# A change to a kernel

A Trainium2 kernel in raw Bass. Each change is traced through the code before it is run; then its result is given, and at the end why.

## The inputs

From the reference program:

~~~python
kernel_name = 'mk_vit_tower_d1_tok_img4096_r4_0de3b4'
~~~

The reference program's inputs, by name, type and shape:

~~~text
x: float32 [64, 128, 64, 2]
L0_tok_log_dt: float32 [128]
L0_tok_B: float32 [128, 64, 2]
L0_tok_inv_A_real: float32 [128, 64]
L0_tok_A_imag: float32 [128, 64]
L0_attn_wq: float32 [1024, 1024]
L0_attn_wk: float32 [256, 1024]
L0_attn_wv: float32 [256, 1024]
L0_attn_wo: float32 [1024, 1024]
L0_ffn_W_base: float32 [1024, 1024]
L0_ffn_b_base: float32 [1024]
L0_ffn_lora_A: float32 [16, 8, 1024]
L0_ffn_lora_B: float32 [16, 1024, 8]
L0_ffn_router_W: float32 [16, 1024]
L0_ffn_router_b: float32 [16]
L0_ffn_domain_prior: float32 [16]
L0_ffn_active: int32 [4]
~~~

## The kernel

This version passes the check below. Parts that the changes do not touch are left out, as marked.

~~~python
import math
from contextlib import ExitStack
import concourse.bass as bass
import numpy as np
from concourse import mybir
P = 128
ALU = mybir.AluOpType
ACT = mybir.ActivationFunctionType
AX_X = mybir.AxisListType.X
F32 = mybir.dt.float32
F16 = mybir.dt.float16
I32 = mybir.dt.int32
CB, T, NS, D = 64, 128, 64, 1024
L0 = 256
L1 = D // L0
CH = 8
NCH = T // CH
HQ, HKV, HD = 32, 8, 32
GR = HQ // HKV
KC = D // P
NQKV = (HQ + 2 * HKV) * HD
NQ, NO = NQKV // P, D // P
NE, NA, R = 16, 4, 8
AR = NA * R + NA
ROUND = 12582912.0
TURN = 6.2831850
XS = 512.0
LSHIFT = 2.0 ** -20
EPS = 1e-5
NEG = -3e38
SCALING = 2.0
C_ID, C_Q, C_L0, C_MASK, C_COS, C_SIN, C_E = 0, 128, 129, 385, 513, 545, 577
C_DR = C_E + 1
C_OWN = C_DR + R
C_ONE = C_OWN + 1
C_ALL = C_ONE + 1
def constants():
# ... lines 38 to 41 left out
    c[:, C_MASK:C_MASK + T] = np.where(np.arange(T)[None, :] <= np.arange(T)[:, None], 0.0, NEG)
    inv = (1.0 / np.float32(10000.0) ** (np.arange(0, HD, 2, dtype=np.float32) / HD)).astype(np.float32)
    ang = (np.arange(T, dtype=np.float32)[:, None] * inv[None, :]).astype(np.float32)
    cos, sin = np.cos(ang.astype(np.float64)), np.sin(ang.astype(np.float64))
    c[:, C_COS:C_COS + HD] = np.concatenate([cos, cos], 1).astype(np.float32) * LSHIFT
    c[:, C_SIN:C_SIN + HD] = np.concatenate([-sin, sin], 1).astype(np.float32) * LSHIFT
    c[0:NE, C_E] = np.arange(NE)
    c[:, C_DR:C_DR + R] = (np.arange(P)[:, None] % R) == np.arange(R)[None, :]
# ... lines 50 to 52 left out
def token_kernel(nc, sem, x, log_dt, b_re_im, inv_a, a_imag, const, ident, w, tok_h):
    with ExitStack() as ctx:
        def sb(name, shape, dt=F32):
            return ctx.enter_context(nc.sbuf_tensor(name, shape, dt))
        def pb(name, shape, dt=F32):
            return ctx.enter_context(nc.psum_tensor(name, shape, dt))
# ... lines 59 to 77 left out
        NT = 2 * L1 + 2
# ... lines 79 to 91 left out
        kout = ctx.enter_context(nc.sbuf_tensor("kout", [P, 2, 4, 2, L0], F32, side="right"))
# ... lines 93 to 103 left out
        s_tt = sem("tables_turned")
        s_tev = sem("tables_copied")
        s_tabc = sem("chunk_tables")
        s_swap = sem("x_swapped")
# ... lines 108 to 112 left out
        s_sin = sem("sine_ready")
        s_v = sem("v_ready")
        s_c2 = sem("second_c_copied")
        s_z1 = sem("z_first")
        s_z2 = sem("z_second")
        s_z = sem("z_ready")
        s_kp = sem("k_in_psum")
        s_part = sem("maxima_of_parts")
        s_kev = sem("k_copied")
        x_v = x.rearrange("c (j e) n r -> e c j (n r)", e=2)
        out_v = tok_h.rearrange("c h (q e l) -> e c h q l", e=2, l=L0)
        def chunks(eng, body):
            body(-1, 1)
            body(0, 0)
            body(1, 1)
            with eng.Fori(1, NCH // 2 - 2) as pair:
                body(pair * 2, 0)
                body(pair * 2 + 1, 1)
            for ch in range(NCH - 4, NCH):
                body(ch, ch % 2)
        def exists(ch):
            return not isinstance(ch, int) or 0 <= ch < NCH
        def by_step(c):
            return c.unsqueeze(2).to_broadcast([P, CH, L1, CB])
        def by_column(row, r):
            return tabc[:, r, row:row + L1].rearrange("p m h -> p h m").unsqueeze(3).to_broadcast([P, CH, L1, CB])
        block = ctx.enter_context(nc.Block())
        @block.sync
        def _(sp):
            sp.dma_start(const[:, :], ident).then_inc(s_tabin, 16)
            sp.dma_start(ldt[:, :], log_dt.rearrange("(h a) -> h a", a=1)).then_inc(s_tabin, 16)
            sp.dma_start(iar[:, :], inv_a).then_inc(s_tabin, 16)
            sp.dma_start(aim[:, :], a_imag).then_inc(s_tabin, 16)
            sp.dma_start(bri[:, :, :], b_re_im).then_inc(s_tabin, 16)
            def load_x(ch, r):
                for e in range(2):
                    sp.dma_start(xc[e * CB:(e + 1) * CB, r],
                                 x_v[e, :, bass.ds(ch * (CH // 2), CH // 2), :]).then_inc(s_xin[r], 16)
            load_x(0, 0)
            load_x(1, 1)
            at = 0
            for name in ("wq", "wk", "wv"):
                n = w[name].shape[0] // P
                sp.dma_start(w["raw_a"][:, at:at + n], w[name].rearrange("(i p) k -> p i k", p=P)).then_inc(w["qkv_in"], 16)
                at += n
            for h in range(HQ):
                at = h // 16 * 512 + h % GR * P + h // GR % 4 * HD
                sp.dma_start(w["raw_b"][:, :, at:at + HD],
                             w["wo"].rearrange("(i p) k -> p i k", p=P)[:, :, h * HD:(h + 1) * HD]).then_inc(w["wo_in"], 16)
            def body(ch, r):
                if not exists(ch):
                    return
                if exists(ch + 2):
                    sp.wait_ge(s_ct, ch + 1)
                    load_x(ch + 2, r)
                for g in range(CH // 4):
                    sp.wait_ge(s_kev, ch * CH + g * 4 + 4)
                    for e in range(2):
                        sp.dma_start(out_v[e, :, bass.ds(ch * CH + g * 4, 4)],
                                     kout[e * CB:(e + 1) * CB, g % 2]).then_inc(s_kst[g % 2], 16)
            chunks(sp, body)
        @block.gpsimd
        def _(pool):
            def swap(ch, r):
                pool.wait_ge(s_xin[r], (ch - r) * 16 + 32)
                if exists(ch - 2):
                    pool.wait_ge(s_ct, ch - 1)
                for a in range(2):
                    ins = nc.gpsimd.tensor_tensor(xs[:, r, :, :, a], xc[:, r, :, :, 1 - a],
                                                  const[:, C_ONE:C_ONE + 1].unsqueeze(1).to_broadcast([P, CH // 2, NS]), ALU.mult)
                ins.then_inc(s_swap, 1)
            def body(ch, r):
                if not exists(ch):
                    pool.wait_ge(s_tabin, 80)
                    swap(0, 0)
                    swap(1, 1)
                if not exists(ch + 1):
                    return
                nxt = 1 - r
                pool.wait_ge(s_c2, ch + 2)
                pool.wait_ge(s_tabc, ch + 2)
                if exists(ch):
                    pool.wait_ge(s_z, ch + 1)
                nc.gpsimd.tensor_tensor(z2[:, :], by_step(c2[:, :, :]), by_column(L1, nxt), ALU.mult).then_inc(s_z2, 1)
                pool.wait_ge(s_z2, ch + 2)
                pool.wait_ge(s_z1, ch + 2)
                nc.gpsimd.tensor_tensor(z[:, nxt], z[:, nxt], z2[:, :], ALU.add).then_inc(s_z, 1)
                if exists(ch) and exists(ch + 2):
                    swap(ch + 2, r)
# ... lines 202 to 206 left out
        def _(act):
            def step(ins):
                ins.then_inc(s_at, 1)
# ... lines 210 to 221 left out
            for i in range(2):
                nc.scalar.activation(tab[:, i * half:(i + 1) * half, :],
                                     tps[i][:, :, :, :].rearrange("p r a b -> p (r a b)")[:, 0:half * P]
                                     .rearrange("p (a b) -> p a b", b=P), ACT.Copy).then_inc(s_tev, 1)
            def body(ch, r):
                def decay(nxt):
                    act.wait_ge(s_tabc, ch + 2)
                    if exists(ch - 1):
                        act.wait_ge(s_kp, ch * CH)
                    for h in range(CH):
                        ins = nc.scalar.activation(v[:, nxt, h], const[:, C_L0:C_L0 + L0], ACT.Exp,
                                                   scale=tabc[:, nxt, NT - 2, h:h + 1])
                    ins.then_inc(s_e, 1)
                def sine(nxt):
                    act.wait_ge(s_f, ch + 2)
                    nc.scalar.activation(u[:, nxt], u[:, nxt], ACT.Sin, scale=TURN).then_inc(s_sin, 1)
                def copies(h0, h1):
                    for h in range(h0, h1):
                        act.wait_ge(s_kp, ch * CH + h + 1)
                        if h % 4 == 0 and (not isinstance(ch, int) or ch >= 1):
                            act.wait_ge(s_kst[h // 4 % 2], ch * 32)
                        nc.scalar.activation(kout[:, h // 4 % 2, h % 4], kps[h % 4][:, :, :], ACT.Copy).then_inc(s_kev, 1)
                parts = (decay, sine) if r else (sine, decay)
                if exists(ch + 1):
                    act.wait_ge(s_ct, ch + 2)
                    if exists(ch):
                        act.wait_ge(s_z2, ch + 1)
                    nc.scalar.activation(c2[:, :, :], ct2[:, 1 - r], ACT.Copy).then_inc(s_c2, 1)
                    parts[0](1 - r)
                if exists(ch):
                    copies(0, 3)
                if exists(ch + 1):
                    parts[1](1 - r)
                if exists(ch):
                    copies(3, CH)
            chunks(act, body)
        @block.vector
        def _(dve):
            n = [0]
            def step(ins):
                n[0] += 1
                ins.then_inc(s_dt, 1)
                dve.wait_ge(s_dt, n[0])
            V = nc.vector
            TS, TT, STT = V.tensor_scalar, V.tensor_tensor, V.scalar_tensor_tensor
# ... lines 267 to 311 left out
            step(TT(mix[:, 1], g0i, wim[:, :], ALU.mult))
            step(TT(gre[:, 1:L1], mix[:, 0], mix[:, 1], ALU.subtract))
            step(TT(mix[:, 2], g0r, wim[:, :], ALU.mult))
            step(TT(mix[:, 3], g0i, wre[:, :], ALU.mult))
            step(TT(gim[:, 1:L1], mix[:, 2], mix[:, 3], ALU.add))
            step(V.tensor_copy(tab_c[:, 0, 0:L1], gre[:, :]))
            step(TS(tab_c[:, 1, 0:L1], gre[:, :], -1.0, None, ALU.mult))
            step(TS(tab_c[:, 0, L1:2 * L1], gim[:, :], -1.0, None, ALU.mult))
            step(TS(tab_c[:, 1, L1:2 * L1], gim[:, :], -1.0, None, ALU.mult))
            step(V.tensor_copy(tab_c[:, 0, NT - 2], re[:, :]))
            step(V.tensor_copy(tab_c[:, 1, NT - 2], re[:, :]))
            V.tensor_copy(tab_c[:, 1, NT - 1], tab_c[:, 0, NT - 1]).then_inc(s_tabh, 1)
            dve.wait_ge(s_tev, 2)
            def body(ch, r):
                nxt = 1 - r
                if exists(ch + 1):
                    if exists(ch - 1):
                        dve.wait_ge(s_e, ch)
                        dve.wait_ge(s_z2, ch)
                    V.tensor_copy(tabc[:, nxt], tab[:, :, bass.ds((ch + 1) * CH, CH)]).then_inc(s_tabc, 1)
                    dve.wait_ge(s_tabc, ch + 2)
                    for h in range(CH):
                        ins = TS(u[:, nxt, h], const[:, C_L0:C_L0 + L0], tabc[:, nxt, NT - 1, h:h + 1],
                                 const[:, C_Q:C_Q + 1], ALU.mult, ALU.add)
                    ins.then_inc(s_u, 1)
                    dve.wait_ge(s_u, ch + 2)
                    TS(k[:, :], u[:, nxt], ROUND, -ROUND, ALU.add, ALU.add).then_inc(s_k, 1)
                    dve.wait_ge(s_k, ch + 2)
                    TT(u[:, nxt], u[:, nxt], k[:, :], ALU.subtract).then_inc(s_f, 1)
                if exists(ch):
                    dve.wait_ge(s_e, ch + 1)
                    dve.wait_ge(s_sin, ch + 1)
                    TT(v[:, r], v[:, r], u[:, r], ALU.mult).then_inc(s_v, 1)
                if exists(ch + 1):
                    dve.wait_ge(s_ct, ch + 2)
                    if exists(ch - 1):
                        dve.wait_ge(s_kp, ch * CH)
                    TT(z[:, nxt], by_step(ct1[:, nxt]), by_column(0, nxt), ALU.mult).then_inc(s_z1, 1)
                if exists(ch):
                    for i, (raw, come, all_in) in enumerate(((w["raw_a"], w["qkv_in"], 48), (w["raw_b"], w["wo_in"], 16 * HQ))):
                        if not isinstance(ch, int) or ch < 2:
                            dve.wait_ge(come, all_in)
                        n_part = raw.shape[1] * D // NCH
                        V.tensor_reduce(part_max[:, i, bass.ds(ch, 1)],
                                        raw[:, :, :].rearrange("p i k -> p (i k)")[:, bass.ds(ch * n_part, n_part)],
                                        AX_X, ALU.max, apply_absolute_value=True).then_inc(s_part, 1)
            chunks(dve, body)
            dve.wait_ge(s_part, 2 * NCH)
            for i in range(2):
                V.tensor_reduce(w["mx"][:, i:i + 1], part_max[:, i], AX_X, ALU.max).then_inc(w["s_mx"], 1)
        @block.tensor
        def _(pe):
            idt = const[:, C_ID:C_ID + P]
            pe.wait_ge(s_tabh, 1)
            for i in range(NT):
                half = NT // 2
                ps = tps[i // half][:, :, :, :].rearrange("p r a b -> p (r a b)")
                ins = nc.tensor.transpose(ps[:, i % half * P:(i % half + 1) * P], tab_h[:, i], idt)
                if i % half == half - 1:
                    ins.then_inc(s_tt, 1)
            pe.wait_ge(s_tev, 2)
            def turn_c(ch, r):
                pe.wait_ge(s_swap, ch + 1)
                if exists(ch - 2):
                    pe.wait_ge(s_z1, ch - 1)
                    pe.wait_ge(s_c2, ch - 1)
                for j in range(CH // 2):
                    for src, dst in ((xc, ct1), (xs, ct2)):
                        ins = nc.tensor.transpose(dst[:, r, 2 * j:2 * j + 2].rearrange("p a b -> p (a b)"),
                                                  src[:, r, j], idt)
                ins.then_inc(s_ct, 1)
            def body(ch, r):
                if exists(ch):
                    pe.wait_ge(s_z, ch + 1)
                    pe.wait_ge(s_v, ch + 1)
                    for h in range(CH):
                        if h >= 4 or exists(ch - 1):
                            pe.wait_ge(s_kev, ch * CH + (h - 3))
                        for q in range(2):
                            ins = nc.tensor.matmul(kps[h % 4][:, q], z[:, r, h, 2 * q:2 * q + 2].rearrange("p a b -> p (a b)"),
                                                   v[:, r, h], start=True, stop=True)
                        ins.then_inc(s_kp, 1)
                    if exists(ch + 2):
                        turn_c(ch + 2, r)
                else:
                    turn_c(0, 0)
                    turn_c(1, 1)
            chunks(pe, body)
S_QKV, S_O, S_B, S_AR, S_LB, U_SC, U_O, U_B, U_AR, U_L, P_QKV, P_O, P_B, P_AR, P_LB, N_SCALES = range(16)
def prepare_weights(nc, sem, w, keep):
    with ExitStack() as ctx:
        def sb(name, shape, dt=F32):
            return ctx.enter_context(nc.sbuf_tensor(name, shape, dt))
        def pb(name, shape, dt=F32):
            return ctx.enter_context(nc.psum_tensor(name, shape, dt))
        const, id16, scal, minus_half = keep["const"], keep["id16"], keep["scal"], keep["minus_half"]
        raw_a, raw_b = w["raw_a"], w["raw_b"]
        spare = keep["b_lo"][:, :, :].rearrange("p c n -> p (c n)").bitcast(F32).rearrange("p (i n) -> p i n", i=4)
        la, rw, lbt = spare[:, 0], spare[0:NE, 1], spare[:, 2]
# ... lines 411 to 423 left out
        ps_p = pb("ps_p", [P, 2, NA])
        s_in = [w["qkv_in"], w["wo_in"], sem("w_base_loaded"), sem("lora_b_loaded")]
        s_small = sem("small_weights_loaded")
        s_hot = sem("one_hots_step")
# ... lines 428 to 440 left out
        for i in range(NQ):
            for a in range(2):
                jobs.append((raw_a, i, a, "qkv"))
        for i in range(NO):
            for a in range(2):
                jobs.append((raw_b, i, a, "o"))
        for i in range(NO):
            for a in range(2):
                jobs.append((raw_a, i, a, "b"))
        TENSOR = {"qkv": 0, "o": 1, "b": 2}
        J_HOT, J_AR, J_LB, J_PICK, J_END = 14, 16, 2 * NQ, 2 * NQ + 6, 2 * NQ + 2 * NO
        block = ctx.enter_context(nc.Block())
        @block.sync
        def _(sp):
# ... lines 455 to 462 left out
            for c in range(KC):
                sp.dma_start(lb[:, c], w["lora_b"][:, c * P:(c + 1) * P, :].rearrange("e o r -> o e r")).then_inc(s_in[3], 16)
            half = NO // 2
            for i in range(2):
                sp.wait_ge(s_wt, 2 * half * (i + 1))
                sp.dma_start(raw_a[:, i * half:(i + 1) * half],
                             w["wb"][i * half * P:(i + 1) * half * P].rearrange("(i p) k -> p i k", p=P)).then_inc(s_in[2], 16)
        @block.gpsimd
        def _(pool):
            nc.gpsimd.memset(minus_half[:, :], -0.5)
            nc.gpsimd.memset(keep["shift"][:, :], LSHIFT).then_inc(s_cst, 1)
            pool.wait_ge(s_lmx, 1)
            nc.gpsimd.partition_all_reduce(mxa[:, 2:3], mx[:, 2:3], P, bass.bass_isa.ReduceOp.max).then_inc(s_all, 1)
            pool.wait_ge(s_lmx, 3)
            nc.gpsimd.partition_all_reduce(mxa[:, 3:5], mx[:, 3:5], P, bass.bass_isa.ReduceOp.max).then_inc(s_all, 1)
        @block.scalar
        def _(act):
            nc.scalar.activation(id16[:, :], const[:, C_ID:C_ID + P], ACT.Copy).then_inc(s_cst, 1)
            def high(j):
                raw, i, a, name = jobs[j]
                if i == 0 and a == 0:
                    act.wait_ge(s_scal[TENSOR[name]], 1)
                act.wait_ge(s_wt, j + 1)
                nc.scalar.activation(keep[name + "_hi"][:, 4 * a:4 * a + 4, i * P:(i + 1) * P], ring[j % 4][:, :, :],
                                     ACT.Copy, scale=scal[:, S_QKV + TENSOR[name]:S_QKV + TENSOR[name] + 1]).then_inc(s_whi, 1)
            for j in range(J_LB):
                high(j)
# ... lines 490 to 504 left out
        def _(dve):
            V = nc.vector
            TS, TT, STT = V.tensor_scalar, V.tensor_tensor, V.scalar_tensor_tensor
            n = [0]
            k = [0]
            def scale_step(ins):
                n[0] += 1
                ins.then_inc(s_sc, 1)
                dve.wait_ge(s_sc, n[0])
            def hot_step(ins):
                k[0] += 1
                ins.then_inc(s_hot, 1)
                dve.wait_ge(s_hot, k[0])
            def absmax(col, src):
                V.tensor_reduce(mx[:, col:col + 1], src, mybir.AxisListType.XY, ALU.max,
                                apply_absolute_value=True).then_inc(s_lmx, 1)
            def powers(c0, c1):
                m, p, s = mxa[:, c0:c1], scal[:, P_QKV + c0:P_QKV + c1], scal[:, c0:c1]
                scale_step(TS(m, m, 2.0 ** -20, None, ALU.max))
                scale_step(TS(p.bitcast(I32), m.bitcast(I32), 0x7F800000, None, ALU.bitwise_and))
                scale_step(TS(s.bitcast(I32), p.bitcast(I32), -1.0, float((127 + 14 + 127) << 23), ALU.mult, ALU.add))
            def col(i):
                return scal[:, i:i + 1]
            def low(j):
                raw, i, a, name = jobs[j]
                dve.wait_ge(s_whi, j + 1)
                cut = (slice(None), slice(4 * a, 4 * a + 4), slice(i * P, (i + 1) * P))
                STT(keep[name + "_lo"][cut], ring[j % 4][:, :, :], col(S_QKV + TENSOR[name]), keep[name + "_hi"][cut],
                    ALU.mult, ALU.subtract).then_inc(s_wlo, 1)
            dve.wait_ge(s_all, 1)
            powers(0, 1)
            scale_step(TT(col(U_SC), col(P_QKV), col(P_QKV), ALU.mult))
            TS(col(U_SC), col(U_SC), -1.0 / math.sqrt(HD) / 64.0, None, ALU.mult).then_inc(s_scal[0], 1)
            for j in range(J_HOT):
                low(j)
# ... lines 540 to 549 left out
            for j in range(J_HOT, 2 * NQ):
                low(j)
            powers(1, 2)
            STT(col(U_O), col(P_QKV), 2.0 ** -17, col(P_O), ALU.mult, ALU.mult).then_inc(s_scal[1], 1)
            dve.wait_ge(s_ps, 1)
            TS(prs[:, :], ps_p[:, 0], 1e-12, None, ALU.add).then_inc(s_pr, 1)
            for j in range(2 * NQ, J_LB + 2):
                low(j)
            dve.wait_ge(s_in[2], 32)
            absmax(2, raw_a[:, 0:NO, :])
            for j in range(J_LB + 2, J_PICK):
                low(j)
            dve.wait_ge(s_ps, 3)
            absmax(3, ps_ar[:, :, :])
            absmax(4, ps_b[:, :, :])
            for j in range(J_PICK, J_END):
                low(j)
            dve.wait_ge(s_all, 3)
            powers(2, 3)
            TS(col(U_B), col(P_B), 2.0 ** -14 / XS, None, ALU.mult).then_inc(s_scal[2], 1)
            powers(3, 5)
            scale_step(TS(col(U_AR), col(P_AR), 2.0 ** -14 / XS, None, ALU.mult))
            STT(col(U_L), col(P_AR), SCALING * 2.0 ** -17, col(P_LB), ALU.mult, ALU.mult).then_inc(s_scal[3], 1)
            dve.wait_ge(s_pr, 2)
            TT(keep["lp"][:, :], prs[:, :], ps_p[:, 1], ALU.add)
            dve.wait_ge(s_lbt, 4)
            for i in (1, 3):
                rows = slice(32 * i, 32 * i + 32)
                STT(keep["lbs"][rows, :], ps_b[rows].rearrange("p a b -> p (a b)"), scal[rows, S_LB:S_LB + 1],
                    keep["lbs"][rows, :], ALU.mult, ALU.subtract)
            STT(keep["ar_lo"][:, :, :], ps_ar[:, :, :], col(S_AR), keep["ar_hi"][:, :, :], ALU.mult, ALU.subtract)
            for j in range(J_END, len(jobs)):
                low(j)
        @block.tensor
        def _(pe):
            idt = const[:, C_ID:C_ID + P]
            def turn(j):
                raw, i, a, name = jobs[j]
                if i == 0 and a == 0:
                    pe.wait_ge(s_in[TENSOR[name]], {"qkv": 48, "o": 16 * HQ, "b": 32}[name])
                if j >= 4:
                    pe.wait_ge(s_wlo, j - 3)
                for c in range(4):
                    ins = nc.tensor.transpose(ring[j % 4][:, c], raw[:, i, (4 * a + c) * P:(4 * a + c + 1) * P], idt)
                ins.then_inc(s_wt, 1)
            for j in range(J_AR):
                turn(j)
            pe.wait_ge(s_sel, 1)
            for i in range(2):
                ins = nc.tensor.matmul(ps_p[:, i], prw[:, i], hot[:, :], start=True, stop=True)
            ins.then_inc(s_ps, 1)
            for c in range(KC):
                turn(J_AR + c)
                nc.tensor.matmul(ps_ar[:, c, 0:NA * R], la[:, c * P:(c + 1) * P],
                                 sel[:, 0].rearrange("p a r -> p (a r)"), start=True, stop=True)
                ins = nc.tensor.matmul(ps_ar[:, c, NA * R:AR], rw[:, c * P:(c + 1) * P], hot[:, :], start=True, stop=True)
            ins.then_inc(s_ps, 1)
            pe.wait_ge(s_in[3], 16 * KC)
            for c in range(KC):
                ins = nc.tensor.transpose(ps_b[:, c // 4, c % 4 * P:(c % 4 + 1) * P], lb[:, c].rearrange("p e r -> p (e r)"), idt)
            ins.then_inc(s_lbt, 1)
            for j in range(J_LB, J_PICK):
                turn(j)
            pe.wait_ge(s_lbt, 2)
            for i in range(2):
                ins = nc.tensor.matmul(ps_b[:, i], sel[:, :, :, :].rearrange("p i a r -> p (i a r)"),
                                       lbt[:, i * 512:(i + 1) * 512], start=True, stop=True)
            ins.then_inc(s_ps, 1)
            for j in range(J_PICK, len(jobs)):
                turn(j)
def tower(nc, sem, tok_h, keep, out):
    with ExitStack() as ctx:
        def sb(name, shape, dt=F32):
            return ctx.enter_context(nc.sbuf_tensor(name, shape, dt))
        def pb(name, shape, dt=F32):
            return ctx.enter_context(nc.psum_tensor(name, shape, dt))
        const, id16, scal, minus_half, shift = (keep[k] for k in ("const", "id16", "scal", "minus_half", "shift"))
        hin = sb("hin", [P, D])
        stats1 = sb("stats1", [P, 2, 6])
# ... lines 629 to 633 left out
        xt_lo = sb("xt_lo", [P, KC, P], F16)
        rope_a = sb("rope_a", [P, 2, 16, HD])
        rope_b = sb("rope_b", [P, 2, 16, HD])
        heads = sb("heads", [P, 5, 8, P], F16)
        stack = sb("stack", [P, 5, 8, P], F16)
        v_next = sb("v_next", [P, HKV * HD])
        v_cur = sb("v_cur", [P, HKV * HD])
        marks = sb("marks", [P, 4])
        masked = sb("masked", [P, 2, GR, T])
        negmax = sb("negmax", [P, 2, GR])
        probs = sb("probs", [P, 2, GR, T])
        sums = sb("sums", [P, 2, GR])
        rsum = sb("rsum", [P, 2, GR])
        probs_t = sb("probs_t", [P, 4, GR * T])
        at_hi = sb("at_hi", [P, 2, GR, T], F16)
        at_lo = sb("at_lo", [P, 2, GR, T], F16)
        hres = sb("hres", [P, D])
        r = sb("r", [P, D])
# ... lines 652 to 666 left out
        zt = sb("zt", [P, P], F16)
        score = [pb(f"score{i}", [P, GR, T]) for i in range(2)]
        turned = pb("turned", [P, GR, T])
        pv = pb("pv", [P, GR, T])
        bank_a = [pb(f"bank_a{i}", [P, 512]) for i in range(2)]
        bank_b = [pb(f"bank_b{i}", [P, 512]) for i in range(2)]
        s_score = sem("scores")
        s_turn = sem("probs_turned")
# ... lines 675 to 685 left out
        s_exp = sem("probs_ready")
        s_tev = sem("turned_probs_copied")
        s_ahi = sem("attention_high")
        s_vev = sem("v_copied")
        s_hhi = sem("heads_high")
# ... lines 691 to 693 left out
        s_lexp = sem("router_exp")
        s_zev = sem("turned_z_copied")
        s_max = sem("maxima_ready")
        s_rec = sem("sums_inverted")
        s_alo = sem("attention_low")
        s_rope = sem("rope_products")
        s_heads = sem("heads_ready")
# ... lines 701 to 714 left out
        s_rope2 = sem("rope_added")
        s_v = sem("v_taken")
        s_rstd1 = sem("rstd1")
        s_rstd2 = sem("rstd2")
# ... lines 719 to 722 left out
        MADE = {"k": 1, 0: 2, 1: 3, 2: 4, 3: 5}
        TURNED = {0: 1, 1: 2, "k": 3, 2: 4, 3: 5}
        def turns(eng, turn):
            for b in range(-2, 3):
                turn(b, b >= 0, b >= -1, True, b >= 1, b >= 2)
            with eng.Fori(3, CB - 2) as b:
                turn(b, True, True, True, True, True)
            for b in range(CB - 2, CB + 2):
                turn(b, b < CB, b < CB - 1, False, b <= CB, True)
        def some(n):
            return not isinstance(n, int) or n > 0
        def await_(eng, s, n):
            if some(n):
                eng.wait_ge(s, n)
        block = ctx.enter_context(nc.Block())
        @block.sync
        def _(sp):
            def turn(b, attention, qkv, norm, rest, finish):
                if norm:
                    await_(sp, s_xn, b + 2)
                    sp.dma_start(hin[:, :], tok_h[bass.ds(b + 2, 1)].rearrange("o t k -> (o t) k")).then_inc(s_hin, 16)
                if finish:
                    sp.wait_ge(s_lev, (b - 1) * 2)
                    sp.dma_start(out[bass.ds(b - 2, 1)].rearrange("o t k -> (o t) k"), r[:, :]).then_inc(s_out, 16)
                if attention:
                    await_(sp, s_wev, b * 2)
                    sp.dma_start(hres[:, :], tok_h[bass.ds(b, 1)].rearrange("o t k -> (o t) k")).then_inc(s_hres, 16)
            turns(sp, turn)
            sp.wait_ge(s_out, CB * 16)
        @block.gpsimd
        def _(pool):
            def turn(b, attention, qkv, norm, rest, finish):
                def normalise(u):
                    pool.wait_ge(s_rec, b * 8 + (u + 1))
                    pool.wait_ge(s_exp, b * 8 + (u + 1))
                    p = probs[:, u % 2]
                    nc.gpsimd.tensor_tensor(p, p, rsum[:, u % 2].unsqueeze(2).to_broadcast([P, GR, T]),
                                            ALU.mult).then_inc(s_norm, 1)
                def rope(j):
                    n, a, hs = b + 1, j % 2, 8 if j == 0 else 16
                    pool.wait_ge(s_rope, n * 3 + (j + 1))
                    nc.gpsimd.tensor_tensor(rope_a[:, a, 0:hs], rope_a[:, a, 0:hs], rope_b[:, a, 0:hs],
                                            ALU.add).then_inc(s_rope2, 1)
                if attention:
                    normalise(0)
                if norm:
                    pool.wait_ge(s_bn1, (b + 2) * 4 + 4)
                    nc.gpsimd.tensor_tensor(rstd1[:, :], var1[:, :], minus_half[:, :], ALU.pow).then_inc(s_rstd1, 1)
                if attention:
                    pool.wait_ge(s_vev, b + 1)
                    await_(pool, s_pv, b * 2)
                    nc.gpsimd.tensor_tensor(v_cur[:, :], v_next[:, :], shift[:, :].to_broadcast([P, HKV * HD]),
                                            ALU.mult).then_inc(s_v, 1)
                    normalise(1)
                    normalise(2)
                if qkv:
                    rope(0)
                if attention:
                    normalise(3)
                if rest:
                    pool.wait_ge(s_bn2, b * 4)
                    nc.gpsimd.tensor_tensor(rstd2[:, :], var2[:, :], minus_half[:, :], ALU.pow).then_inc(s_rstd2, 1)
                if attention:
                    normalise(4)
                if qkv:
                    rope(1)
                if attention:
                    normalise(5)
                if qkv:
                    rope(2)
                if attention:
                    normalise(6)
                if rest:
                    pool.wait_ge(s_yn, b)
                    nc.gpsimd.tensor_tensor(r[:, :], r[:, :], keep["bias"][:, :], ALU.add).then_inc(s_bias, 1)
                if attention:
                    normalise(7)
            turns(pool, turn)
        @block.scalar
        def _(act):
            A = nc.scalar.activation
            def turn(b, attention, qkv, norm, rest, finish):
                n, m, p = b + 1, b + 2, b - 1
                def exps(u):
                    act.wait_ge(s_max, b * 8 + (u + 1))
                    if u >= 2 or some(b):
                        act.wait_ge(s_turn, b * 8 + (u - 1))
                        act.wait_ge(s_rec, b * 8 + (u - 1))
                    for g in range(GR):
                        ins = A(probs[:, u % 2, g], masked[:, u % 2, g], ACT.Exp, bias=negmax[:, u % 2, g:g + 1],
                                scale=-1.0, accum_out=sums[:, u % 2, g:g + 1])
                    ins.then_inc(s_exp, 1)
                def copy_turned(c, u):
                    act.wait_ge(s_turn, c * 8 + (u + 1))
                    if u >= 4 or some(c):
                        act.wait_ge(s_pv, c * 2 + u // 4)
                    A(probs_t[:, u % 4], turned[:, :, :].rearrange("p g t -> p (g t)"), ACT.Copy).then_inc(s_tev, 1)
                def attention_high(c, a):
                    act.wait_ge(s_pv, c * 2 + (a + 1))
                    await_(act, s_w, c * 2)
                    A(at_hi[:, a], pv[:, :, :], ACT.Copy).then_inc(s_ahi, 1)
                def heads_high(c):
                    job = 0 if c == "k" else c // 2 + 1
                    act.wait_ge(s_rope2, n * 3 + (job + 1))
                    if some(n):
                        act.wait_ge(s_st, n * 5 - (5 - TURNED[c]))
                    if c == "k":
                        src = rope_a[:, 0, 0:8].unsqueeze(2).to_broadcast([P, 8, 2, HD])
                        dst = heads[:, 4].rearrange("p h (s w d) -> p h s w d", s=2, w=2)[:, :, :, 0]
                    else:
                        src = rope_a[:, job % 2, c % 2 * 8:c % 2 * 8 + 8].unsqueeze(2).to_broadcast([P, 8, 2, HD])
                        dst = heads[:, c, :, 0:2 * HD].rearrange("p h (s d) -> p h s d", s=2)
                    A(dst, src, ACT.Copy).then_inc(s_hhi, 1)
                def copy_stack(of, c):
                    at = 4 if c == "k" else c
                    act.wait_ge(s_st, of * 5 + TURNED[c])
                    if some(of):
                        act.wait_ge(s_score, of * 8 - (8 - min(2 * at + 2, 8)))
                    A(stack[:, at], bank_a[0 if c == 2 else 1][:, :].bitcast(F16).rearrange("p (h t) -> p h t", t=T),
                      ACT.Copy).then_inc(s_sev, 1)
                def high(dst, bank, i, ready, count, free, used, done):
                    act.wait_ge(ready, count + (i + 1))
                    await_(act, free, used)
                    A(dst[:, 4 * i:4 * i + 4], bank[:, :].rearrange("p (c t) -> p c t", c=4), ACT.Copy).then_inc(done, 1)
                def x_high(i):
                    high(xt_hi, bank_a[0], i, s_xt, m * 2, s_q, m * 2, s_xhi)
                def y_high(i):
                    high(yt_hi, bank_b[i], i, s_yt, p * 2, s_ff, p * 2, s_yhi)
# ... lines 851 to 862 left out
                if qkv:
                    act.wait_ge(s_kv, n + 1)
                    await_(act, s_v, n)
                    A(v_next[:, :], bank_a[0][:, HKV * HD:2 * HKV * HD], ACT.Copy).then_inc(s_vev, 1)
                if attention:
                    exps(2)
# ... lines 869 to 908 left out
                if rest:
                    act.wait_ge(s_zt, b)
                    await_(act, s_lo, p * 2)
                    A(zt[:, :], pv[:, 0, 0:P // 2].bitcast(F16), ACT.Copy).then_inc(s_zev, 1)
            turns(act, turn)
        @block.vector
        def _(dve):
            V = nc.vector
            TS, TT, STT = V.tensor_scalar, V.tensor_tensor, V.scalar_tensor_tensor
            def col(i):
                return scal[:, i:i + 1]
            def turn(b, attention, qkv, norm, rest, finish):
                n, m, p, f = b + 1, b + 2, b - 1, b - 2
                def maxima(u):
                    dve.wait_ge(s_score, b * 8 + (u + 1))
                    if u >= 2 or some(b):
                        dve.wait_ge(s_exp, b * 8 + (u - 1))
                    V.memset(marks[:, u % 2:u % 2 + 1], 0.0)
                    for g in range(GR):
                        ins = V.tensor_tensor_reduce(masked[:, u % 2, g], score[u % 2][:, g], const[:, C_MASK:C_MASK + T],
                                                     col(U_SC), 3e38, ALU.add, ALU.min, negmax[:, u % 2, g:g + 1])
                    ins.then_inc(s_max, 1)
                def invert(u):
                    dve.wait_ge(s_exp, b * 8 + (u + 1))
                    if u >= 2 or some(b):
                        dve.wait_ge(s_norm, b * 8 + (u - 1))
                    V.reciprocal(rsum[:, u % 2], sums[:, u % 2]).then_inc(s_rec, 1)
                def attention_low(c, a):
                    dve.wait_ge(s_ahi, c * 2 + (a + 1))
                    await_(dve, s_w, c * 2)
                    TT(at_lo[:, a], pv[:, :, :], at_hi[:, a], ALU.subtract).then_inc(s_alo, 1)
                def rope(j):
                    if j == 0:
# ... lines 942 to 946 left out
                    a = j % 2
                    if j == 2 or some(n):
                        done = n * 5 + (1 if j == 2 else 0)
                        dve.wait_ge(s_hhi, done)
                        dve.wait_ge(s_heads, done)
                    src = src.rearrange("p (h d) -> p h d", d=HD)
                    half = HD // 2
                    cos = const[:, C_COS:C_COS + HD].unsqueeze(1).to_broadcast([P, hs, HD])
                    TT(rope_a[:, a, 0:hs], src, cos, ALU.mult)
                    for lo, hi in ((0, half), (half, 0)):
# ... lines 957 to 959 left out
                def heads_low(c):
                    dve.wait_ge(s_hhi, n * 5 + MADE[c])
                    if c == "k":
                        at, full = 4, rope_a[:, 0, 0:8]
                        dst = heads[:, 4].rearrange("p h (s w d) -> p h s w d", s=2, w=2)[:, :, :, 1]
                    else:
                        at, full = c, rope_a[:, (c // 2 + 1) % 2, c % 2 * 8:c % 2 * 8 + 8]
                        dst = heads[:, c, :, 2 * HD:4 * HD].rearrange("p h (s d) -> p h s d", s=2)
                    hi = heads[:, at, :, 0:HD].unsqueeze(2).to_broadcast([P, 8, 2, HD])
                    TT(dst, full.unsqueeze(2).to_broadcast([P, 8, 2, HD]), hi, ALU.subtract).then_inc(s_heads, 1)
                def norm_stats(src, stats, mv, var, mark, s_bn, c, last):
                    for i in range(2):
                        if last is not None:
                            last(i)
                        V.bn_stats(stats[:, i], src[:, i * 512:(i + 1) * 512]).then_inc(s_bn, 1)
                    dve.wait_ge(s_bn, c * 4 + 2)
                    V.memset(mark, 0.0)
                    V.bn_aggr(mv[:, :], stats[:, :, :].rearrange("p a b -> p (a b)")).then_inc(s_bn, 1)
                    dve.wait_ge(s_bn, c * 4 + 3)
                    TS(var[:, :], mv[:, 1:2], EPS, 1.0 / (XS * XS), ALU.add, ALU.mult).then_inc(s_bn, 1)
                def low(dst, hi, bank, i, s_hi, count, done):
                    dve.wait_ge(s_hi, count + (i + 1))
                    TT(dst[:, 4 * i:4 * i + 4], bank[:, :].rearrange("p (c t) -> p c t", c=4), hi[:, 4 * i:4 * i + 4],
                       ALU.subtract).then_inc(done, 1)
                def add_wo(i):
                    dve.wait_ge(s_w, p * 2 + (i + 1))
                    if i == 0:
                        dve.wait_ge(s_hres, b * 16)
                        await_(dve, s_out, p * 16)
                    cut = slice(i * 512, (i + 1) * 512)
                    STT(r[:, cut], bank_b[1 - i][:, :], col(U_O), hres[:, cut], ALU.mult, ALU.add).then_inc(s_wev, 1)
                    dve.wait_ge(s_wev, p * 2 + (i + 1))
                def add_out(i, bank, scale, ready, before, count, done):
                    dve.wait_ge(ready, f * 2 + (i + 1))
                    dve.wait_ge(before, count)
                    cut = slice(i * 512, (i + 1) * 512)
                    STT(r[:, cut], bank[:, :], col(scale), r[:, cut], ALU.mult, ALU.add).then_inc(done, 1)
# ... lines 997 to 1011 left out
                if norm:
                    dve.wait_ge(s_rstd1, m + 1)
                    await_(dve, s_xt, m * 2)
                    TS(xn[:, :], hin[:, :], mv1[:, 0:1], rstd1[:, 0:1], ALU.subtract, ALU.mult).then_inc(s_xn, 1)
                if attention:
# ... lines 1017 to 1039 left out
                if rest:
                    dve.wait_ge(s_rstd2, b)
                    await_(dve, s_yt, p * 2)
                    TS(yn[:, :], r[:, :], mv2[:, 0:1], rstd2[:, 0:1], ALU.subtract, ALU.mult).then_inc(s_yn, 1)
                if attention:
# ... lines 1045 to 1061 left out
                if rest:
                    dve.wait_ge(s_ar, b)
                    STT(logit[:, :], bank_b[0][:, NA * R:AR], col(U_AR), keep["lp"][:, :], ALU.mult, ALU.add).then_inc(s_zd, 1)
                    dve.wait_ge(s_zd, p * 4 + 1)
                    V.tensor_reduce(lmax[:, :], logit[:, :], AX_X, ALU.max, negate=True).then_inc(s_lmax, 1)
                if attention:
                    invert(6)
                if rest:
# ... lines 1070 to 1076 left out
                    dve.wait_ge(s_z, b)
                    await_(dve, s_zt, p)
                    zb = za[:, :].unsqueeze(1).to_broadcast([P, 2, NA * R])
                    V.tensor_copy(zs[:, 0], zb).then_inc(s_zd, 1)
                    dve.wait_ge(s_zd, p * 4 + 4)
                    TT(zs[:, 1], zb, zs[:, 0], ALU.subtract).then_inc(s_zs, 1)
                if norm:
                    low(xt_lo, xt_hi, bank_a[0], 0, s_xhi, m * 2, s_xlo)
                if attention:
                    maxima(7)
                if qkv:
                    heads_low(2)
                    heads_low(3)
                if attention:
                    invert(7)
                if norm:
                    low(xt_lo, xt_hi, bank_a[0], 1, s_xhi, m * 2, s_xlo)
            turns(dve, turn)
        @block.tensor
        def _(pe):
            MM = nc.tensor.matmul
            idt = const[:, C_ID:C_ID + P]
            def turn(b, attention, qkv, norm, rest, finish):
                n, m, p, f = b + 1, b + 2, b - 1, b - 2
                def scores(u):
                    if u in (0, 4, 6):
                        pe.wait_ge(s_sev, b * 5 + {0: TURNED["k"], 4: TURNED[2], 6: TURNED[3]}[u])
                    if u >= 2 or some(b):
                        pe.wait_ge(s_max, b * 8 + (u - 1))
                    for g in range(GR):
                        h = u * GR + g
                        ins = MM(score[u % 2][:, g], stack[:, h // 8, h % 8], stack[:, 4, u], start=True, stop=True)
                    ins.then_inc(s_score, 1)
                def turn_probs(c, u):
                    pe.wait_ge(s_norm, c * 8 + (u + 1))
                    if u > 0 or some(c):
                        pe.wait_ge(s_tev, c * 8 + u)
                    for g in range(GR):
                        ins = nc.tensor.transpose(turned[:, g], probs[:, u % 2, g], idt)
                    ins.then_inc(s_turn, 1)
                def attend(c, a):
                    pe.wait_ge(s_tev, c * 8 + (4 * a + 4))
                    pe.wait_ge(s_v, c + 1)
                    if a == 1 or some(c):
                        pe.wait_ge(s_ahi, c * 2 + a)
                        pe.wait_ge(s_alo, c * 2 + a)
                    if a == 1:
                        await_(pe, s_zev, c)
                    for k in range(4):
                        ins = MM(pv[32 * k:32 * k + 32].rearrange("p g t -> p (g t)"),
                                 v_cur[:, (4 * a + k) * HD:(4 * a + k + 1) * HD], probs_t[:, k],
                                 start=True, stop=True, tile_position=(0, 32 * k))
                    ins.then_inc(s_pv, 1)
                def dense(bank, lhs, name, cols, part, done):
                    hi, lo = keep[name + "_hi"], keep[name + "_lo"]
                    for c in range(4 * part, 4 * part + 4):
                        for i, (x, w) in enumerate(((lhs[0], hi), (lhs[0], lo), (lhs[1], hi))):
                            ins = MM(bank, x(c), w[:, c, cols], start=(c == 0 and i == 0), stop=(c == KC - 1 and i == 2))
                    if part == 1:
                        ins.then_inc(done, 1)
                def by_chunk(t):
                    return lambda c: t[:, c]
                xt = (by_chunk(xt_hi), by_chunk(xt_lo))
                yt = (by_chunk(yt_hi), by_chunk(yt_lo))
                at = tuple((lambda t: lambda c: t[:, c // 4, c % 4])(t) for t in (at_hi, at_lo))
                def kv(part):
                    if part == 0:
                        pe.wait_ge(s_xhi, n * 2 + 2)
                        pe.wait_ge(s_xlo, n * 2 + 2)
                        if some(n):
                            pe.wait_ge(s_sev, b * 5 + TURNED[2])
                    dense(bank_a[0][:, :], xt, "qkv", slice(1024, 1536), part, s_kv)
                def q(j, part):
                    if j == 0 and part == 0:
                        await_(pe, s_sev, n * 5)
                    elif part == 0:
                        pe.wait_ge(s_rope, n * 3 + 1)
                        pe.wait_ge(s_vev, n + 1)
                    dense(bank_a[1 - j][:, :], xt, "qkv", slice(j * 512, (j + 1) * 512), part, s_q)
                def wo(j, part):
                    if j == 0 and part == 0:
                        pe.wait_ge(s_ahi, p * 2 + 2)
                        pe.wait_ge(s_alo, p * 2 + 2)
                    if part == 0 and some(p):
                        pe.wait_ge(s_lev, p * 2 - (1 - j))
                    dense(bank_b[1 - j][:, :], at, "o", slice(j * 512, (j + 1) * 512), part, s_w)
                def turn_heads(of, c, free):
                    pe.wait_ge(s_heads, of * 5 + MADE[c])
                    for s, count in free:
                        pe.wait_ge(s, count)
                    bank = bank_a[0 if c == 2 else 1][:, :].bitcast(F16)
                    for h in range(8):
                        ins = nc.tensor.transpose(bank[:, h * T:(h + 1) * T], heads[:, 4 if c == "k" else c, h], id16[:, :])
                    ins.then_inc(s_st, 1)
                def turn_norm(src, bank, i, done):
                    for c in range(4):
                        ins = nc.tensor.transpose(bank[:, c * T:(c + 1) * T], src[:, (4 * i + c) * P:(4 * i + c + 1) * P], idt)
                    ins.then_inc(done, 1)
                def ffn(j, part):
                    dense(bank_b[1 - j][:, :], yt, "b", slice(j * 512, (j + 1) * 512), part, s_ff)
                def lora(j):
                    pe.wait_ge(s_fev, f * 2 + (j + 1))
                    MM(bank_b[1 - j][:, :], zt[:, :], keep["lbs"][:, j * 512:(j + 1) * 512],
                       start=True, stop=True).then_inc(s_lo, 1)
                if attention:
                    scores(0)
                if finish:
                    pe.wait_ge(s_z, f + 1)
                    ffn(1, 0)
                    pe.wait_ge(s_zev, f + 1)
                    lora(0)
                if attention:
# ... lines 1189 to 1208 left out
                if rest:
                    wo(0, 0)
                if attention:
                    turn_probs(b, 1)
                if rest:
                    wo(0, 1)
                if attention:
                    scores(3)
                if rest:
                    wo(1, 0)
                if attention:
                    turn_probs(b, 2)
                if rest:
                    wo(1, 1)
                if attention:
                    scores(4)
# ... lines 1225 to 1275 left out
                if rest:
                    pe.wait_ge(s_zs, b)
                    used = b * 2 + 1 if attention else b * 2
                    pe.wait_ge(s_ahi, used)
                    pe.wait_ge(s_alo, used)
                    nc.tensor.transpose(pv[:, 0, 0:P // 2].bitcast(F16), zs[:, :, :, :].rearrange("p a b c -> p (a b c)"),
                                        id16[:, :]).then_inc(s_zt, 1)
            turns(pe, turn)
def vit_tower_kernel(nc, x, log_dt, b_re_im, inv_a, a_imag, wq, wk, wv, wo, wb, b_base, lora_a, lora_b,
                     router_w, router_b, prior, active, const_in, out):
    tok_h = nc.dram_tensor("tok_h", [CB, T, D], F32).ap()
    with ExitStack() as ctx:
        def sem(name):
            return ctx.enter_context(nc.semaphore(name))
        def sb(name, shape, dt=F32):
            return ctx.enter_context(nc.sbuf_tensor(name, shape, dt))
        const = sb("const", [P, C_ALL])
        raw_scope = ctx.enter_context(ExitStack())
        raw_a = raw_scope.enter_context(nc.sbuf_tensor("raw_a", [P, NQ, D], F32, side="right"))
        raw_b = raw_scope.enter_context(nc.sbuf_tensor("raw_b", [P, NO, D], F32, side="right"))
        weights = {"wq": wq, "wk": wk, "wv": wv, "wo": wo, "wb": wb, "b_base": b_base, "lora_a": lora_a,
                   "lora_b": lora_b, "router_w": router_w, "router_b": router_b, "prior": prior, "active": active,
                   "raw_a": raw_a, "raw_b": raw_b, "qkv_in": sem("qkv_loaded"), "wo_in": sem("wo_loaded"),
# ... lines 1299 to 1311 left out
_INS = ['x', 'L0_tok_log_dt', 'L0_tok_B', 'L0_tok_inv_A_real', 'L0_tok_A_imag', 'L0_attn_wq', 'L0_attn_wk', 'L0_attn_wv',
        'L0_attn_wo', 'L0_ffn_W_base', 'L0_ffn_b_base', 'L0_ffn_lora_A', 'L0_ffn_lora_B', 'L0_ffn_router_W',
        'L0_ffn_router_b', 'L0_ffn_domain_prior', 'L0_ffn_active']
def kernel(**inputs):
# ... lines 1316 to 1321 left out
    for name in _INS:
        a = _np.ascontiguousarray(inputs[name])
        arrays[f"in_{name}_dram"] = a
        args.append(nc.dram_tensor(f"in_{name}_dram", a.shape, _mybir.dt.from_np(a.dtype), kind="ExternalInput").ap())
    arrays["constants_dram"] = constants()
    args.append(nc.dram_tensor("constants_dram", (P, C_ALL), F32, kind="ExternalInput").ap())
    args.append(nc.dram_tensor("out_0_dram", (CB, T, D), F32, kind="ExternalOutput").ap())
# ... lines 1329 to 1332 left out
~~~

## The check

Each version is built for the chip and then run in the instruction-level simulator with its race detector on. The run must end, and the outputs must be finite and agree with the reference within bounds. A version can fail by a data race, a semaphore race, a deadlock, NaN or inf, wrong values, a read of memory that it has not written, or a refusal by the build. The simulator fills memory that was never written with NaN and refuses most reads of bytes that still belong to an earlier tile.

## Change 1, to the kernel above

~~~diff
--- before.py
+++ after.py
@@ -155,10 +155,7 @@
                 n = w[name].shape[0] // P
                 sp.dma_start(w["raw_a"][:, at:at + n], w[name].rearrange("(i p) k -> p i k", p=P)).then_inc(w["qkv_in"], 16)
                 at += n
-            for h in range(HQ):
-                at = h // 16 * 512 + h % GR * P + h // GR % 4 * HD
-                sp.dma_start(w["raw_b"][:, :, at:at + HD],
-                             w["wo"].rearrange("(i p) k -> p i k", p=P)[:, :, h * HD:(h + 1) * HD]).then_inc(w["wo_in"], 16)
+            sp.dma_start(w["raw_b"][:, :, :], w["wo"].rearrange("(i p) k -> p i k", p=P)).then_inc(w["wo_in"], 16)
             def body(ch, r):
                 if not exists(ch):
                     return
@@ -348,7 +345,7 @@
                         dve.wait_ge(s_kp, ch * CH)
                     TT(z[:, nxt], by_step(ct1[:, nxt]), by_column(0, nxt), ALU.mult).then_inc(s_z1, 1)
                 if exists(ch):
-                    for i, (raw, come, all_in) in enumerate(((w["raw_a"], w["qkv_in"], 48), (w["raw_b"], w["wo_in"], 16 * HQ))):
+                    for i, (raw, come, all_in) in enumerate(((w["raw_a"], w["qkv_in"], 48), (w["raw_b"], w["wo_in"], 16))):
                         if not isinstance(ch, int) or ch < 2:
                             dve.wait_ge(come, all_in)
                         n_part = raw.shape[1] * D // NCH
@@ -586,7 +583,7 @@
             def turn(j):
                 raw, i, a, name = jobs[j]
                 if i == 0 and a == 0:
-                    pe.wait_ge(s_in[TENSOR[name]], {"qkv": 48, "o": 16 * HQ, "b": 32}[name])
+                    pe.wait_ge(s_in[TENSOR[name]], {"qkv": 48, "o": 16, "b": 32}[name])
                 if j >= 4:
                     pe.wait_ge(s_wlo, j - 3)
                 for c in range(4):
@@ -1115,17 +1112,10 @@
                         ins = nc.tensor.transpose(turned[:, g], probs[:, u % 2, g], idt)
                     ins.then_inc(s_turn, 1)
                 def attend(c, a):
-                    pe.wait_ge(s_tev, c * 8 + (4 * a + 4))
-                    pe.wait_ge(s_v, c + 1)
-                    if a == 1 or some(c):
-                        pe.wait_ge(s_ahi, c * 2 + a)
-                        pe.wait_ge(s_alo, c * 2 + a)
-                    if a == 1:
-                        await_(pe, s_zev, c)
                     for k in range(4):
-                        ins = MM(pv[32 * k:32 * k + 32].rearrange("p g t -> p (g t)"),
-                                 v_cur[:, (4 * a + k) * HD:(4 * a + k + 1) * HD], probs_t[:, k],
-                                 start=True, stop=True, tile_position=(0, 32 * k))
+                        for g in range(GR):
+                            ins = MM(pv[g * HD:(g + 1) * HD, k], v_cur[:, (4 * a + k) * HD:(4 * a + k + 1) * HD],
+                                     probs_t[:, k, g * T:(g + 1) * T], start=True, stop=True, tile_position=(0, g * HD))
                     ins.then_inc(s_pv, 1)
                 def dense(bank, lhs, name, cols, part, done):
                     hi, lo = keep[name + "_hi"], keep[name + "_lo"]
~~~

### Trace

1. The diff, hunk by hunk.
 - Hunk 1: 32 strided loads of `wo` into `raw_b` become one load; `wo_in` now gets 16 in all.
 - Hunk 2: the DVE wait on `wo_in` in `part_max` goes from `16 * HQ` to 16.
 - Hunk 3: the PE wait for the "o" tensor in `turn` goes from 512 to 16.
 - Hunk 4: `attend(c, a)` loses its waits on `s_tev`, `s_v`, `s_ahi`, `s_alo` and `s_zev`. Its 4 matmuls of 512 columns become 16 of 128 columns, with a new layout in the `pv` bank (operands `v_cur`, `probs_t`).

2. Is the new load the right shape, and are its counts right? `raw_b` is [128, 8, 1024] F32 and the source `(i p) k -> p i k` is [128, 8, 1024]. Partitions are outermost and the last dim is a contiguous 4 KiB run. One DMA gives 16, and both printed consumers wait for 16. The Trainium skill (the DMA page) says that the full 16 means all data has landed. No increment from another load meets this count, since no other printed load uses `wo_in`. Closed.

3. Does the unpermuted `wo` match the new `pv` layout? Formerly head h went to column `h//16*512 + h%4*128 + h//4%4*32`: chunk 4a+g, rows 32k, with h = (4a+k)*4+g. Now the output is `pv[g*HD:(g+1)*HD, k]`, so at chunk 4a+k row g*32+d holds head (4a+k)*4+g. The natural column of that head is (16a+4k+g)*32+d = (4a+k)*128 + 32g + d. For h=5: k=1, g=1, chunk 1, rows 32..63, columns 160..191. `at` picks `t[:, c // 4, c % 4]`, that is a and k. `at_hi` and `at_lo` are copied whole from `pv`, so they follow. The values agree.

4. Are the new matmuls legal? The stationary operand is [128, 32], the moving one [128, 128], the output 32 partitions starting at 0, 32, 64 or 96, and `tile_position=(0, g*HD)` matches the output start. Each write is 512 bytes inside one 2 KiB bank. Four `start=True` groups share each quadrant of the bank at columns k*128. By the PSUM page of the Trainium skill a first matmul clears bits over the bank and quadrant, not data; every group here is a single matmul, so no later accumulation is harmed. The column tiles share a bank on disjoint partitions. Closed.

5. The removed waits, one by one. First `s_zev`: for `attend(c, 1)` with c >= 1 it protected the `zt` transpose in `pv` until ACT had copied it. The call belongs in turn c+1, since the old `await_(pe, s_zev, c)` follows the transpose of turn c, and `wo(0, 0)` of turn c+1 waits `s_ahi` for it. In turn b = c+1 the printed `pe.wait_ge(s_zev, f + 1)` has f+1 = b-1 = c. For c = 0 the old wait was skipped. If the call stands after the start of the turn, this one is covered.

6. `s_ahi` and `s_alo` before `attend(c, 0)`: needed 2c, for c >= 1. `wo(0, 0)` in turn c waits `p * 2 + 2` = 2c on both. It comes early in the turn, so `attend(c, 0)` after it is covered. Before `attend(c, 1)`: needed 2c+1. For c >= 1 the `zt` transpose at the end of turn c waits `used = b * 2 + 1` on both. For c = 0 turn 0 has `rest` false, and cover could come through `turn_probs(0, 7)`, `s_norm` 8, `s_exp` and `s_rec`, whose positions in ACT's and DVE's order are left out. Undecided there, plausible otherwise.

7. `s_v`: `attend(c, 0)` reads `v_cur`. Pool issues the `v_cur` write before `normalise(1)`, and PE waits for that in `turn_probs(b, 1)` through `s_norm` b*8+2. Each Q7 core does its own share in order, so the completion of `normalise(1)` implies the `v_cur` write if `attend(c, 0)` comes after `turn_probs(c, 1)`. It has to come after four probability turns, so this one is likely covered.

8. `s_tev`: who orders the ACT writes of `probs_t` before the PE reads? `copy_turned(c, u)` waits `s_turn` c*8+u+1, writes `probs_t[:, u % 4]` and increments `s_tev`. For a = 0 slots u = 0..3 are needed, so `s_tev` c*8+4. `turn_probs(c, u)` waits `s_tev` c*8+u, so only a preceding `turn_probs(c, 4)` gives c*8+4; after `turn_probs(c, 3)` alone PE has only c*8+3, and slot 3 is open. The call site is left out, so a = 0 is not decided.

9. For a = 1 slots u = 4..7 are needed, so `s_tev` c*8+8. `turn_probs(c, 7)` waits only c*8+7. Its own transposes feed `copy_turned(c, 7)`, so that copy necessarily runs after it. The first PE wait on `s_tev` that reaches c*8+8 is `turn_probs(c+1, 0)`, with `s_tev` (c+1)*8+0. For a middle trip, c = 9: the wait for 80 comes with `turn_probs(10, 0)`, and might precede `attend(9, 1)`.

10. The last trip: c = 63, `attend(63, 1)` in turn b = 64. `turns` gives `attention = b < CB`, false, so the attention path has no unit of b = 64, and `turn_probs(64, 0)` would have no scores. The needed count is 512. The printed PE waits available before `wo(0, 0)` in this turn are `s_z` 63, `s_zev` 63 and `s_fev` in `lora`. `s_zev` 63 comes from ACT's copy at the end of turn 63. Could that copy lie after `copy_turned(63, 7)` on ACT? `normalise(7)` is the last Pool work of its turn and the PE `zt` transpose ends the turn; the ACT and PE calls for unit 7 are left out. `s_ahi` 128 at `wo(0, 0)` cannot help, since it needs the `s_pv` of this very attend.

11. Does PE order help? PE queue order sets transpose 7 before the matmuls, but not ACT's copy, which lies between them on another engine. `turned` and `probs_t[:, 3]` are different memories, so the matmul for k = 3 can read `probs_t[:, 3]` while ACT is still writing it. The new matmuls read slots 0, 1, 2 and 3 at once after the call, with no wait inside.

12. Would the bad read be of unwritten memory instead? From unit 4 on, each slot already holds an earlier unit's data, so the read is stale and finite. Only an early `attend(0, 0)` could read a never-written slot, and step 8 leaves that open. The unordered pair of ACT write and PE read is the event a race detector reports.

13. Could a deadlock or a semaphore race come in? From `attend` only waits were removed, and `s_pv` still increments once per attend, on the last of 16 matmuls, which complete in program order by the TensorE page of the Trainium skill. ACT, DVE and Pool counts in `tower` are unchanged. Neither arises.

14. Weighing. The load, the counts, the layout and the tile positions hold. Of the removed waits, `s_zev` and `s_v` and most of `s_ahi`/`s_alo` have other cover, while `s_tev` for the second half has none visible, above all in turn 64 with no following `turn_probs`. The call sites are left out, so a hidden ordering remains possible. The forecast is a data race on `probs_t` between ACT's `copy_turned` and PE's `attend`, with a `pv` overwrite as a second candidate.

Verdict before the run: it fails with a data race (chance of passing: 7 in 100).

### Result

The version failed with a data race.

~~~text
RaceCondition: Single-core race (core 0)
READ(probs_t) without proper synchronization with prior op WRITE(probs_t) which is Activation instruction #400, but this READ is only synchronized with Activation instructions through #395.
Prior Instruction I-2479 : ACT Activation wait:S[probs_turned]>=4 out=[dt.float32@probs_t_set+1536:[[2048, 128], [1, 512]]] in=[dt.float32@turned_set:[[512, 128], [1, 512]], 0, 1, 0] func=ActivationFunctionType.Copy  update:S[turned_probs_copied]++1
Current Instruction I-4710 :  PE Matmult out=[dt.float32@pv_set+384:[[512, 32], [1, 128]]] in=[dt.float32@probs_t_set+1536:[[2048, 128], [1, 128]], dt.float32@v_cur_set+96:[[256, 128], [1, 32]]] start_tensor_calc=True stop_tensor_calc=True tile_size=(128, 32) tile_position=(0, 0) 
~~~

## Trying a fix

Step 8 found it. PE instruction I-4710 reads `probs_t` at 1536, slot 3, and `v_cur` at 96, so it is k = 3 of `attend(0, 0)`. The writer, ACT #400 waiting for `probs_turned` 4, is `copy_turned(0, 3)`; PE is synchronized only through ACT #395.

~~~diff
--- before.py
+++ after.py
@@ -1113,4 +1113,11 @@
                     ins.then_inc(s_turn, 1)
                 def attend(c, a):
+                    pe.wait_ge(s_tev, c * 8 + (4 * a + 4))
+                    pe.wait_ge(s_v, c + 1)
+                    if a == 1 or some(c):
+                        pe.wait_ge(s_ahi, c * 2 + a)
+                        pe.wait_ge(s_alo, c * 2 + a)
+                    if a == 1:
+                        await_(pe, s_zev, c)
                     for k in range(4):
                         for g in range(GR):
~~~

`s_tev` at c*8+4 or c*8+8 orders all four slot copies before the sixteen matmuls. The other waits protect `v_cur` and the reuse of `pv`, at the counts that the passing kernel used, and `s_pv` still rises once per call, so no deadlock is expected. The single `wo` load and the new head layout stay. What remains is wrong values from that layout, which the race could have hidden; steps 3 and 4 make that unlikely. Chance of passing: 94 in 100.

The patched version passed the check.

The run confirms that the patched version is free of the race on `probs_t`, and that the single `wo` load, its counts and the new `pv` layout pass together; it was not run on a chip. The patch cures the fault and gives up only the removal of the waits. The `s_tev` line alone closes the reported pair. The waits on `s_v`, `s_ahi`, `s_alo` and `s_zev` came back with it, and no run tested whether any of them is needed.

## Why change 1 failed

The deciding rule is that PE queue order does not order an ACT write. The architecture page of the Trainium skill says that engines run in parallel and synchronize only through semaphores. Before the change, `pe.wait_ge(s_tev, c * 8 + (4 * a + 4))` made PE wait for the fourth copy of each half. A chip could be harmed too: the matmul may read slot 3 before the copy lands (not run).

The trace in hindsight. Steps 8 and 11 decided it, and both hold. The ranking in step 14 ("above all in turn 64") leaned on the second half; the reported pair is in the first half at c = 0, which step 8 left undecided because the call site is not printed. The result settles that doubt. Steps 5, 6, 7 and 10 rested on unseen call positions, and the runs do not settle them. The second candidate, a `pv` overwrite, stays unsettled for the failing version; the patched version has its waits back. The pass of the patched version supports the layout and counts of steps 2 to 4.

To carry over. When waits are removed from a matmul that reads several slots filled by another engine, count what the preceding waits on the reading engine prove for the last slot: a chain that waits for copy u - 1 before step u does not by itself cover the final copy, which needs another wait that proves it.
